# A change to a kernel

A Trainium2 kernel in raw Bass. Each change is traced through the code before it is run; then its result is given, and at the end why.

## The inputs

The reference program's inputs, by name, type and shape:

~~~text
x: float32 [64, 128, 128]
adj: float32 [64, 128, 128]
L0_gnn_W: float32 [128, 128]
L0_gnn_b: float32 [128]
L1_gnn_W1: float32 [128, 64]
L1_gnn_b1: float32 [128]
L1_gnn_W2: float32 [128, 128]
L1_gnn_b2: float32 [128]
L1_gnn_Wa: float32 [128, 128]
L1_gnn_Wd1: float32 [128, 128]
L1_gnn_bd1: float32 [128]
L1_gnn_Wd2: float32 [128, 128]
L1_gnn_bd2: float32 [128]
L2_gnn_W1: float32 [128, 128]
L2_gnn_b1: float32 [128]
L2_gnn_W2: float32 [128, 128]
L2_gnn_b2: float32 [128]
L2_gnn_W_ih: float32 [384, 128]
L2_gnn_W_hh: float32 [384, 128]
L2_gnn_b_ih: float32 [384]
L2_gnn_b_hh: float32 [384]
L3_gnn_W: float32 [256, 128]
L3_gnn_b: float32 [128]
~~~

## The kernel

This version passes the check below. Parts that the changes do not touch are left out, as marked.

~~~python
from contextlib import ExitStack
import numpy as np
import concourse.bass as bass
from concourse import mybir
F32 = mybir.dt.float32
BF16 = mybir.dt.bfloat16
I32 = mybir.dt.int32
ALU = mybir.AluOpType
ACT = mybir.ActivationFunctionType
AX = mybir.AxisListType
B, N, D = 64, 128, 128
NG = 64
GB = 4
G = B // GB
GC = GB * D
NS = 12
NS3 = 20
LATE = NS3 - NS
NR = -(-N // NS)
BPG = NS // 4
BPG3 = NS3 // 4
CC = 2 * GC
HC = GC
UNROLL = GB * BPG // 2
STEPS = G * UNROLL
NO_SLOT = 200.0
CUTOFF = 5.0
WIDTH = np.float32(CUTOFF) / np.float32(NG - 1)
COEFF = float(np.float32(-0.5) / (WIDTH * WIDTH))
LN2 = float(np.log(2.0))
SOFT_MAX = 20.0
EXP_MAX = float(np.exp(SOFT_MAX))
LN_EPS = 1e-5
DEG_EPS = 1e-8
WA, W1, W2, WD1, WD2, M1, M2, IH, HH = 0, 1, 2, 3, 4, 5, 6, 7, 10
NW = 13
WORK_SIZE = 12900
LOADS = 26
def due(value, base=0):
    return 0 if isinstance(value, int) and value <= 0 else value + base
def active(h, n):
    return not isinstance(h, int) or 0 <= h < n
def group_steps(eng, body, depth, head=6):
    for t in range(head):
        body(t, t % 2)
    with eng.Fori(0, (G - head) // 2) as i:
        for u in range(2):
            body(i * 2 + (head + u), u)
    for t in range(G, G + depth):
        body(t, t % 2)
def chunk_steps(eng, step, depth):
    for k in range(UNROLL):
        step(0, k, k)
    with eng.Fori(1, G) as m:
        for k in range(UNROLL):
            step(m, k, m * UNROLL + k)
    for k in range(depth):
        step(G, k, STEPS + k)
def graph_steps(eng, body, depth):
    for t in range(4):
        body(t, t % 2)
    with eng.Fori(0, (B - 4) // 2) as i:
        for u in range(2):
            body(i * 2 + (4 + u), u)
    for t in range(B, B + depth):
        body(t, t % 2)
def late_steps(eng, body):
    for t in range(8):
        body(t, t % 2, t % 4)
    with eng.Fori(0, (G - 8) // 4) as i:
        for k in range(4):
            body(i * 4 + (8 + k), k % 2, k)
    for t in range(G, G + 6):
        body(t, t % 2, t % 4)
def place(m, k):
    j = 2 * k
    return m * GB + j // BPG, 4 * (j % BPG), j % BPG == BPG - 1
def carries():
    side = [None] * UNROLL
    for k in reversed(range(UNROLL)):
        _, slot, split = place(0, k)
        if slot or split:
            after_ = side[k + 1] if k + 1 < UNROLL else None
            after_split = k > 0 and place(0, k - 1)[2]
            side[k] = 0 if split else 9 if after_ == 0 or after_split else 0
    return side
CARRY = carries()
def build(nc, io):
    ctx = ExitStack()
    with ctx:
        def sb(name, shape, dt=F32):
            return ctx.enter_context(nc.sbuf_tensor(name, shape, dt))
        def sem(name):
            return ctx.enter_context(nc.semaphore(name))
        X = sb("X", [128, B * D])
        AT = sb("AT", [128, B * N])
        YR = sb("YR", [128, 2, B * N])
        Y, R = YR[:, 0, :], YR[:, 1, :]
        RANK = sb("RANK", [128, B * N], BF16)
        IOTA = sb("IOTA", [128, (NS + 4) * N], BF16)
        WT = sb("WT", [128, NW, 128])
# ... lines 102 to 106 left out
        ones = sb("ones", [128, NG])
        onesb = sb("onesb", [128, 128], BF16)
        OV = sb("OV", [128, B])
        OVB = sb("OVB", [128, B], BF16)
        OFFE = sb("OFFE", [128, B])
        OFFI = sb("OFFI", [128, B])
        ACL = sb("ACL", [128, B * LATE])
        IOTAC = sb("IOTAC", [128, N])
        NEGC = sb("NEGC", [1, GC], BF16)
        CS = sb("CS", [128, LATE])
        B2R = sb("B2R", [128, N])
        ROWB = sb("ROWB", [128, 4, 128])
        COLB = sb("COLB", [128, 16])
        STAT = sb("STAT", [128, 3, B])
        STATB = sb("STATB", [128, 2, GB * 8 + 16])
        ONE = sb("ONE", [1, 128])
        MX = sb("MX", [128, 24])
        FLAG = sb("FLAG", [1, 8], I32)
        WORK = sb("WORK", [128, WORK_SIZE])
        PS = ctx.enter_context(nc.psum_tensor("PS", [128, 8 * 512], F32))
        acD = nc.dram_tensor("ac_slots", (NR * STEPS, 2, HC), F32, kind="Internal").ap()
# ... lines 128 to 131 left out
        offc = COLB[:, 10:11]
        bih, bhh = COLB[:, 4:7], COLB[:, 7:10]
        DEG, LNS, LNB = STAT[:, 0, :], STAT[:, 1, :], STAT[:, 2, :]
        def bank(k, n=1):
            return PS[:, k * 512:(k + n) * 512]
        class Carve:
            def __init__(self):
                self.at = 0
            def __call__(self, words, dt=F32):
                a = WORK[:, self.at:self.at + words]
                self.at += words
                assert self.at <= WORK_SIZE, self.at
                return a if dt == F32 else a.bitcast(dt)
        def gsl(t, k=GC):
            return bass.ds(t * k, k)
        def by4(ap):
            return ap.rearrange("p (b n) -> p b n", b=GB)
# ... lines 149 to 171 left out
        s_p2 = [sem(f"l0_{n}") for n in ("support", "support_copied", "out", "x", "xb")]
# ... lines 173 to 196 left out
        s_p6 = [sem(f"l2m_{n}") for n in ("ht", "htc", "m1", "m1c", "m2", "m2c", "msg", "msgc")]
        s_p8 = [sem(f"l2g_{n}") for n in ("rz", "n", "sig", "rh", "pre", "tanh", "dif", "zd", "new", "t", "x")]
# ... lines 199 to 204 left out
                                             "acc", "fold", "x")}
        s_out = sem("out_stored")
        s_flag = sem("flag_made")
        s_off = sem("late_offsets")
        s_ladj = [sem("late_adj0"), sem("late_adj1")]
        s_late = {n: sem(f"late_{n}") for n in (
            "edge", "ri", "rib", "ofb", "ag", "ags", "ma", "rk", "pa", "pa2", "z", "sm", "sq", "g", "rit", "ritc",
            "d1", "d", "pre", "gath", "acv", "acl", "ex", "mn", "ln", "sp", "wf", "m1", "m2", "y", "ya", "b2")}
        def leave_round(eng, r):
            eng.drain().then_inc(s_gen, 1)
            eng.wait_ge(s_gen, due(r * 5))
            eng.sem_inc(s_passed, 1)
        c = Carve()
        NATW = c(NW * 128).rearrange("p (w n) -> p w n", w=NW)
        W3N = c(256).rearrange("p (w n) -> p w n", w=2)
        ROWN = c(512)
        MLN2 = c(128)
        ADJ = [c(GC), c(GC)]
        MASK = [c(GC // 2, BF16), c(GC // 2, BF16)]
        SUMW2 = c(1)
        PINF = c(64)
        c = Carve()
        HB = [c(GC), c(GC)]
        TB = [c(GC), c(GC)]
        XB = [c(GC), c(GC)]
        UB = [c(GC), c(GC)]
        VB = [c(GC), c(GC)]
        RZ = [c(2 * GC), c(2 * GC)]
        NB_ = [c(GC), c(GC)]
        c = Carve()
        OH = [c(CC // 2, BF16), c(CC // 2, BF16)]
        PA = [c(CC), c(CC)]
        PA2 = [c(CC), c(CC)]
        ZC = c(HC)
        GA = [c(HC), c(HC)]
        SP = [c(CC), c(CC)]
        GS = [c(CC), c(CC)]
        HS = c(10 * N).rearrange("p (s i) -> p s i", i=N)
        YT = c(N)
        RF = [c(128) for _ in range(GB)]
        c = Carve()
        LADJ = [c(GC), c(GC)]
        RI = [c(GC) for _ in range(4)]
        RIT = [c(GC) for _ in range(4)]
        UPTO = c(GC)
        OFB = [c(GC // 2, BF16) for _ in range(2)]
        RIB = [c(GC // 2, BF16) for _ in range(2)]
        AGS = [c(GC), c(GC)]
        MA = [c(GC // 2, BF16) for _ in range(2)]
        LPA = [c(GC), c(GC)]
        LPA2 = [c(GC), c(GC)]
        LGA = c(GC)
        LSP = [c(GC), c(GC)]
        LM = c(GC)
        LD1 = c(GB * LATE)
        LD = [c(GB * LATE), c(GB * LATE)]
        c = Carve()
        OH3 = [c(NS3 * N // 2, BF16).rearrange("p (s i) -> p s i", i=N) for _ in range(2)]
        PARTS = [c(3 * D, BF16).rearrange("p (k w n) -> p k w n", k=3, w=2) for _ in range(2)]
        REM = [c(2 * D).rearrange("p (w n) -> p w n", w=2) for _ in range(2)]
        ACT_ = [c(N), c(N)]
        AC = [c(NS), c(NS)]
        ACC = [c(GC).rearrange("p (s o) -> p s o", o=D) for _ in range(2)]
        MSG = [[c(GC).rearrange("p (s o) -> p s o", o=D) for _ in range(BPG3 - 1)] for _ in range(2)]
        SHR = c(N // 2, BF16)
        SHV = c(1)
        IOTA3 = c(NS3 * N // 2, BF16).rearrange("p (s i) -> p s i", i=N)
        def spread(ap, b, split):
            if split:
                return ap[:, bass.ds(b * N, 2 * N)].rearrange("p (g a i) -> p g a i", g=2, a=1)\
                    .to_broadcast([128, 2, 4, N])
            return ap[:, gsl(b, N)].rearrange("p (a i) -> p a i", a=1).to_broadcast([128, 8, N])
        def spread_rank(b):
            return RANK[:, gsl(b, N)].rearrange("p (a i) -> p a i", a=1).to_broadcast([128, NS3, N])
        def slots_of(ap, split):
            return ap.rearrange("p (g s i) -> p g s i", g=2, i=N) if split else \
                ap.rearrange("p (s i) -> p s i", i=N)
        def general_rounds(eng, one_round, late, last_dma=False):
            many = eng.value_load(FLAG[0:1, 0:1], min_val=0, max_val=1)
            with eng.If(many > 0):
                with eng.Fori(1, NR) as r:
                    one_round(r)
                    if last_dma:
                        eng.wait_ge(s_acd, due((r + 1) * (16 * STEPS)))
                        eng.sem_inc(s_passed, 1)
                    leave_round(eng, r)
            with eng.Else():
                late_steps(eng, late)
        def slot_adj(v, b, s):
            return AC[v][:, s:s + 1] if s < NS else ACL[:, bass.ds(b * LATE + (s - NS), 1)]
        def g4(ap, q):
            return ap[:, q * N:(q + 1) * N]
        block = ctx.enter_context(nc.Block())
        @block.sync
        def _(sp):
            def load_adj(t, u):
                if not active(t, G):
                    return
                sp.wait_ge(s_deg, due(t - 1))
                sp.wait_ge(s_tp, due(t - 1))
                sp.dma_start(by4(ADJ[u]), io["adj"][bass.ds(t * GB, GB), :, :]
                             .rearrange("b i j -> i b j")).then_inc(s_adj[u], 16)
# ... lines 307 to 313 left out
            def save_ac(base):
                def step(m, k, t):
                    h = t - 1
                    if not active(h, STEPS):
                        return
                    sp.wait_ge(s_zc, due(h + 1, base))
                    sp.dma_start(acD[bass.ds(h + base, 1)].rearrange("c h w -> (c h) w"),
                                 ZC[0:NG + 1:NG, :]).then_inc(s_acd, 16)
                return step
# ... lines 323 to 326 left out
            def late(t, u, r4):
                if active(t, G):
                    sp.wait_ge(s_late["ag"], due(t - 1))
                    sp.dma_start(by4(LADJ[u]), io["adj"][bass.ds(t * GB, GB), :, :]
                                 .rearrange("b i j -> i b j")).then_inc(s_ladj[u], 16)
# ... lines 332 to 350 left out
                def load_ac(t, u):
                    if active(t, B):
                        sp.wait_ge(s_l3["act"], due(t - 1))
                        sp.dma_start(ACT_[u][0:NS, :], ac_rows[bass.ds(t, 1)].rearrange("a s i -> (a s) i"))\
                          .then_inc(s_l3[f"ac{u}"], 16)
# ... lines 356 to 358 left out
            for k in range(G):
                sp.dma_start(io["out"][k * GB:(k + 1) * GB].rearrange("b n d -> n b d"),
                             by4(X[:, k * GC:(k + 1) * GC])).then_inc(s_out, 16)
            sp.wait_ge(s_out, 16 * G)
        @block.gpsimd
        def _(pool):
            nc.gpsimd.memset(ident[:, :], 0.0).then_inc(s_gp, 1)
            nc.gpsimd.memset(identb[:, :], 0.0).then_inc(s_gp, 1)
            nc.gpsimd.memset(upto[:, :], 0.0).then_inc(s_gp, 1)
            nc.gpsimd.memset(ones[:, :], 1.0).then_inc(s_gp, 1)
            nc.gpsimd.memset(MLN2[:, :], -LN2).then_inc(s_gp, 1)
            nc.gpsimd.memset(PINF[:, :], -0.5).then_inc(s_gp, 1)
            nc.gpsimd.memset(MX[:, :], 0.0).then_inc(s_gp, 1)
            nc.gpsimd.memset(COLB[:, 11:16], -0.5).then_inc(s_gp, 1)
            nc.gpsimd.memset(ONE[:, :], 1.0).then_inc(s_gp, 1)
            nc.gpsimd.memset(onesb[:, :], 1.0).then_inc(s_gp, 1)
            pool.wait_ge(s_gp, 10)
            nc.gpsimd.affine_select(out=ident[:, :], in_=ident[:, :], compare_op=ALU.not_equal, fill=1.0,
# ... lines 377 to 400 left out
            pool.wait_ge(s_phase, 5)
            def ln_root(layer, add_bias=None):
                base = layer * G
                def step(t, u):
                    if active(t, G):
                        pool.wait_ge(s_var, due(t + 1, base))
                        v = LNS[:, bass.ds(t * GB, GB)]
                        nc.gpsimd.tensor_tensor(v, v, COLB[:, 11:15], ALU.pow).then_inc(s_rs, 1)
                    if add_bias is not None:
                        add_bias(t, u)
                return step
            def xb0(t, u):
                if active(t, G):
                    pool.wait_ge(s_p2[3], due(t - 1))
                    nc.gpsimd.tensor_tensor(by4(XB[u]), by4(X[:, gsl(t)]),
                                            ROWB[:, 0:1, :].to_broadcast([128, GB, 128]), ALU.add)\
                      .then_inc(s_p2[4], 1)
            group_steps(pool, ln_root(0, xb0), 0)
            pool.drain().then_inc(s_phase, 1)
            pool.wait_ge(s_phase, 10)
            group_steps(pool, ln_root(1), 0)
            pool.drain().then_inc(s_phase, 1)
            pool.wait_ge(s_phase, 15)
            def weigh(base, rbase):
                def step(m, k, t):
                    if not active(t, STEPS):
                        return
                    u = k % 2
                    b, slot, split = place(m, k)
                    if slot == 0 or split:
                        b2, q = (b + 1, 2 * k // BPG + 1) if split else (b, 2 * k // BPG)
                        pool.wait_ge(s_gp2, due((b2 - 3) * BPG, base * 2))
                        pool.sem_inc(s_passed, 1)
                        nc.gpsimd.tensor_copy(RF[q], R[:, gsl(b2, 128)]).then_inc(s_rf, 1)
                    pool.wait_ge(s_oh, due(t + 1, base))
                    pool.wait_ge(s_z, due(t - 1, base))
                    pool.sem_inc(s_passed, 1)
                    nc.gpsimd.tensor_tensor(slots_of(PA[u], split), slots_of(OH[u], split),
                                            spread(AT, b, split), ALU.mult).then_inc(s_pa, 1)
                    pool.wait_ge(s_pa, due(t + 1, base))
                    pool.wait_ge(s_gp2, due(2 * (t - 1), base * 2))
                    nc.gpsimd.tensor_tensor(PA2[u], PA[u], PA[u], ALU.mult).then_inc(s_pa2, 1)
                return step
            chunk_steps(pool, weigh(0, 0), 0)
            pool.drain().then_inc(s_phase, 1)
            pool.wait_ge(s_phase, 20)
            def late(t, u, r4):
                h = t - 3
                if active(h, G):
                    v = 1 - u
                    pool.wait_ge(s_late["pa"], due(h + 1))
                    pool.wait_ge(s_late["gath"], due(h - 1))
                    nc.gpsimd.tensor_tensor(LPA2[v], LPA[v], LPA[v], ALU.mult).then_inc(s_late["pa2"], 1)
                if active(t, G):
                    pool.wait_ge(s_late["edge"], due(2 * (t + 1)))
                    nc.gpsimd.tensor_tensor(RI[r4], RI[r4], UPTO, ALU.mult).then_inc(s_late["ri"], 1)
            general_rounds(pool, lambda r: chunk_steps(pool, weigh(r * STEPS, r * B), 0), late)
            pool.drain().then_inc(s_phase, 1)
            pool.wait_ge(s_phase, 25)
            def xb1(t, u):
                if active(t, G):
                    pool.wait_ge(s_p5[6], due(t - 1))
                    nc.gpsimd.tensor_tensor(by4(XB[u]), by4(X[:, gsl(t)]),
                                            ROWB[:, 1:2, :].to_broadcast([128, GB, 128]), ALU.add)\
                      .then_inc(s_p5[7], 1)
# ... lines 466 to 471 left out
            def blend(t, u):
                h = t - 1
                if active(h, G):
                    v = 1 - u
                    ht = R[:, gsl(h)]
                    pool.wait_ge(s_p8[5], due(h + 1))
                    pool.wait_ge(s_p8[9], due(h - 1))
                    nc.gpsimd.tensor_tensor(UB[v], ht, NB_[v], ALU.subtract).then_inc(s_p8[6], 1)
                    pool.wait_ge(s_p8[6], due(h + 1))
                    nc.gpsimd.tensor_tensor(UB[v], UB[v], RZ[v][:, GC:2 * GC], ALU.mult).then_inc(s_p8[7], 1)
                    pool.wait_ge(s_p8[7], due(h + 1))
                    nc.gpsimd.tensor_tensor(UB[v], UB[v], NB_[v], ALU.add).then_inc(s_p8[8], 1)
            group_steps(pool, blend, 1)
            pool.drain().then_inc(s_phase, 1)
# ... lines 486 to 496 left out
                def remainders(t, u):
                    if active(t, B):
                        y2 = YR[:, :, gsl(t, 128)]
                        pool.wait_ge(s_l3["c1"], due(t + 1))
                        pool.wait_ge(s_l3["c2"], due(t - 1))
                        pool.sem_inc(s_passed, 1)
                        nc.gpsimd.tensor_tensor(REM[u], y2, PARTS[u][:, 0], ALU.subtract).then_inc(s_l3["r1"], 1)
                        pool.wait_ge(s_l3["c2"], due(t + 1))
                        nc.gpsimd.tensor_tensor(PARTS[u][:, 2], REM[u], PARTS[u][:, 1], ALU.subtract)\
                          .then_inc(s_l3["c3"], 1)
# ... lines 507 to 574 left out
            def ln_shift(layer, t):
                dve.wait_ge(s_rs, due(t + 1, layer * G))
                dve.wait_ge(s_bn, due((t + 1) * (2 * GB + 1), layer * G * (2 * GB + 1)))
                v, s = LNS[:, bass.ds(t * GB, GB)], LNB[:, bass.ds(t * GB, GB)]
                if layer == 0:
                    nc.vector.tensor_tensor(v, v, DEG[:, bass.ds(t * GB, GB)], ALU.mult).then_inc(s_prep, 1)
                    dve.wait_ge(s_prep, due(t + 7))
                nc.vector.tensor_tensor(s, s, v, ALU.mult).then_inc(s_hu, 1)
# ... lines 583 to 601 left out
            def norm1(t, u):
                if active(t, G):
                    ln_stats(1, t, u)
                if active(t - 1, G):
                    ln_shift(1, t - 1)
# ... lines 607 to 609 left out
            def sum_slots(dst, lo, hi):
                return nc.vector.reduce_sum(dst, HS[:, lo:hi, :].rearrange("p s i -> p i s"), AX.X)
# ... lines 612 to 719 left out
                        nc.vector.tensor_scalar(MA[v], AGS[v], 0.0, None, ALU.not_equal).then_inc(s_late["ma"], 1)
# ... lines 721 to 730 left out
                        nc.vector.tensor_tensor(by4(RI[r4]), c_, lo, ALU.is_gt).then_inc(s_late["edge"], 1)
                        dve.wait_ge(s_late["ri"], due(t))
                        nc.vector.tensor_tensor(by4(UPTO), c_, hi, ALU.is_le).then_inc(s_late["edge"], 1)
# ... lines 734 to 755 left out
            def norm2(t, u):
                if active(t, G):
                    ln_stats(2, t, u)
                if active(t - 1, G):
                    ln_shift(2, t - 1)
                h = t - 4
                if active(h, G):
                    dve.wait_ge(s_p6[4], due(h + 1))
                    dve.wait_ge(s_p6[6], due(h - 1))
                    nc.vector.tensor_scalar(UB[u], bank(4 + u), 0.0, None, ALU.max).then_inc(s_p6[5], 1)
# ... lines 766 to 768 left out
            def gates(t, u):
                h = t - 1
                if active(t, G):
                    dve.wait_ge(s_p8[2], due(t + 1))
                    dve.wait_ge(s_p8[1], due(t + 1))
                    dve.wait_ge(s_p8[5], due(t - 1))
                    nc.vector.scalar_tensor_tensor(VB[u], bank(3), bhn, RZ[u][:, 0:GC], ALU.add, ALU.mult)\
                      .then_inc(s_p8[3], 1)
                    dve.wait_ge(s_p8[3], due(t + 1))
                    nc.vector.tensor_tensor(VB[u], VB[u], bank(2), ALU.add).then_inc(s_p8[4], 1)
                if active(h, G):
                    dve.wait_ge(s_p8[9], due(h + 1))
                    nc.vector.tensor_tensor(X[:, gsl(h)], bank(4 + (1 - u)), X[:, gsl(h)], ALU.add)\
                      .then_inc(s_p8[10], 1)
# ... lines 783 to 785 left out
            def norm3(t, u):
                if active(t, G):
                    ln_stats(3, t, u)
                if active(t - 1, G):
                    ln_shift(3, t - 1)
                h = t - 3
                if active(h, G):
                    dve.wait_ge(s_p9[2], due(h + 1))
                    pq = bank(4 if u else 6, 2).rearrange("p (b w n) -> p b w n", b=GB, w=2)
                    nc.vector.tensor_tensor(by4(Y[:, gsl(h)]), pq[:, :, 0, :],
                                            ROWB[:, 2:3, :].to_broadcast([128, GB, 128]), ALU.add)\
                      .then_inc(s_p9[3], 1)
# ... lines 798 to 901 left out
        def _(act):
# ... lines 903 to 926 left out
            def store_at(t, u):
                if active(t, G):
                    act.wait_ge(s_tp, due(t + 1))
                    nc.scalar.copy(AT[:, gsl(t)], bank(u)).then_inc(s_at, 1)
# ... lines 931 to 940 left out
            def ln_apply(layer, t, u, free_sem, per):
                act.wait_ge(s_hu, due(t + 1, layer * G))
                act.wait_ge(free_sem, due((t - 1) * per))
                for q in range(GB):
                    last = nc.scalar.activation(
                        HB[u][:, q * D:(q + 1) * D], X[:, bass.ds(t * GC + q * D, D)], ACT.Relu,
                        bias=LNB[:, bass.ds(t * GB + q, 1)], scale=LNS[:, bass.ds(t * GB + q, 1)])
                last.then_inc(s_h, 1)
            def layer0(t, u):
                if active(t - 1, G):
                    ln_apply(0, t - 1, 1 - u, s_p2[0], 1)
                h = t - 2
                if active(h, G):
                    act.wait_ge(s_p2[0], due(h + 1))
                    act.wait_ge(s_p2[2], due(h - 1))
                    nc.scalar.copy(TB[u], bank(u)).then_inc(s_p2[1], 1)
# ... lines 957 to 959 left out
            def into1(t, u):
                if active(t - 1, G):
                    ln_apply(1, t - 1, 1 - u, s_p3[0], 1)
                h = t - 2
                if active(h, G):
                    act.wait_ge(s_p3[0], due(h + 1))
                    act.wait_ge(s_p3[2], due(h - 1))
                    nc.scalar.copy(TB[u], bank(u)).then_inc(s_p3[1], 1)
                e = t - 3
                if active(e, G):
                    act.wait_ge(s_p3[2], due(e + 1))
                    nc.scalar.copy(R[:, gsl(e)], bank(2 + (1 - u))).then_inc(s_p3[3], 1)
            group_steps(act, into1, 3)
            act.drain().then_inc(s_phase, 1)
            act.wait_ge(s_phase, 15)
            def edges1(base):
                def step(m, k, t):
                    h = t - 1
                    if active(h, STEPS):
                        u = (k - 1) % 2
                        act.wait_ge(s_z, due(h + 1, base))
                        act.wait_ge(s_acd, due(h * 16, base * 16))
                        nc.scalar.copy(ZC, bank(0)).then_inc(s_zc, 1)
                        act.wait_ge(s_pre, due(h - 1, base))
                        nc.scalar.activation(GA[u], bank(0), ACT.Square, bias=offc).then_inc(s_sq, 1)
                        act.wait_ge(s_sq, due(h + 1, base))
                        nc.scalar.activation(GA[u], GA[u], ACT.Exp, scale=COEFF).then_inc(s_g, 1)
                    e = t - 2
                    if active(e, STEPS):
                        v = k % 2
                        act.wait_ge(s_hm, due(e - 1, base))
                        act.wait_ge(s_gp2, due(2 * e + 1, base * 2))
                        nc.scalar.copy(GS[v][:, 0:HC], bank(1)).then_inc(s_gc, 1)
                        act.wait_ge(s_pre, due(e + 1, base))
                        act.wait_ge(s_wf, due(e - 1, base))
                        nc.scalar.activation(SP[v], bank(2 if v == 0 else 6, 2), ACT.Exp, bias=b1c).then_inc(s_ex, 1)
                        act.wait_ge(s_gp2, due(2 * e + 2, base * 2))
                        nc.scalar.copy(GS[v][:, HC:CC], bank(1)).then_inc(s_gc, 1)
                        act.wait_ge(s_min, due(e + 1, base))
                        nc.scalar.activation(SP[v], SP[v], ACT.Ln, bias=1.0).then_inc(s_ln, 1)
                return step
            chunk_steps(act, edges1(0), 3)
            act.drain().then_inc(s_phase, 1)
            act.wait_ge(s_phase, 20)
            def late(t, u, r4):
                v = 1 - u
                if isinstance(t, int) and t == 0:
                    act.wait_ge(s_late["b2"], 2)
                    nc.scalar.copy(B2R[:, :], bank(7)[:, 0:N]).then_inc(s_late["b2"], 1)
                h = t - 4
                if active(h, G):
                    act.wait_ge(s_late["pre"], due(h + 1))
                    act.wait_ge(s_late["wf"], due(h - 1))
                    nc.scalar.activation(LSP[u], bank(4), ACT.Exp, bias=b1c).then_inc(s_late["ex"], 1)
                h = t - 1
                if active(h, G):
                    act.wait_ge(s_late["ag"], due(h + 1))
                    act.wait_ge(s_late["pa"], due(h - 1))
                    nc.scalar.copy(AGS[v], bank(0)).then_inc(s_late["ags"], 1)
                h = t - 4
                if active(h, G):
                    act.wait_ge(s_late["mn"], due(h + 1))
                    nc.scalar.activation(LSP[u], LSP[u], ACT.Ln, bias=1.0).then_inc(s_late["ln"], 1)
                h = t - 3
                if active(h, G):
                    act.wait_ge(s_late["z"], due(h + 1))
                    act.wait_ge(s_late["pre"], due(h))
                    nc.scalar.activation(LGA[0:NG, :], bank(3)[0:NG, :], ACT.Square, bias=offc[0:NG, :])\
                      .then_inc(s_late["sq"], 1)
                    act.wait_ge(s_late["sq"], due(h + 1))
                    nc.scalar.activation(LGA[0:NG, :], LGA[0:NG, :], ACT.Exp, scale=COEFF)\
                      .then_inc(s_late["g"], 1)
                    act.wait_ge(s_late["rit"], due(h + 1))
                    act.wait_ge(s_late["y"], due(h - 3))
                    nc.scalar.copy(RIT[(r4 - 3) % 4], bank(1)).then_inc(s_late["ritc"], 1)
                if active(t, G):
                    act.wait_ge(s_late["rk"], due(t - 1))
                    nc.scalar.copy(by4(OFB[u]), OFFE[:, bass.ds(t * GB, GB)].rearrange("p (g a) -> p g a", a=1)
                                   .to_broadcast([128, GB, N])).then_inc(s_late["ofb"], 1)
                    act.wait_ge(s_late["ri"], due(t + 1))
                    nc.scalar.copy(RIB[u], RI[r4]).then_inc(s_late["rib"], 1)
                h = t - 4
                if active(h, G):
                    act.wait_ge(s_late["acv"], due(h + 1))
                    nc.scalar.activation(ACL[:, gsl(h, GB * LATE)], bank(5)[:, 16:16 + GB * LATE], ACT.Relu)\
                      .then_inc(s_late["acl"], 1)
            general_rounds(act, lambda r: chunk_steps(act, edges1(r * STEPS), 3), late)
            act.drain().then_inc(s_phase, 1)
            act.wait_ge(s_phase, 25)
            def nodes1(t, u):
                if active(t, G):
                    act.wait_ge(s_p5[1], due(t + 1))
                    nc.scalar.activation(TB[u], TB[u], ACT.Exp).then_inc(s_p5[2], 1)
                    act.wait_ge(s_p5[2], due(t + 1))
                    nc.scalar.activation(TB[u], TB[u], ACT.Ln, bias=1.0).then_inc(s_p5[3], 1)
            group_steps(act, nodes1, 0)
            act.drain().then_inc(s_phase, 1)
            act.wait_ge(s_phase, 30)
            def messages(t, u):
# ... lines 1059 to 1062 left out
                if active(h, G):
                    act.wait_ge(s_p6[0], due(h + 1))
                    nc.scalar.copy(R[:, gsl(h)], bank(u)).then_inc(s_p6[1], 1)
                h = t - 3
                if active(h, G):
                    act.wait_ge(s_p6[2], due(h + 1))
                    act.wait_ge(s_p6[4], due(h - 1))
                    nc.scalar.activation(TB[v], bank(2 + v), ACT.Relu, bias=m1c).then_inc(s_p6[3], 1)
                h = t - 5
                if active(h, G):
# ... lines 1073 to 1076 left out
            act.wait_ge(s_phase, 35)
            def gates(t, u):
                if active(t, G):
                    act.wait_ge(s_p8[0], due(t + 1))
                    act.wait_ge(s_p8[8], due(t - 1))
                    for k in range(2):
                        last = nc.scalar.activation(RZ[u][:, k * GC:(k + 1) * GC], bank(k), ACT.Sigmoid,
                                                    bias=brz[:, k:k + 1])
                    last.then_inc(s_p8[2], 1)
                    act.wait_ge(s_p8[4], due(t + 1))
                    nc.scalar.activation(NB_[u], VB[u], ACT.Tanh, bias=bin_).then_inc(s_p8[5], 1)
            group_steps(act, gates, 0)
            act.drain().then_inc(s_phase, 1)
            act.wait_ge(s_phase, 40)
            def into3(t, u):
# ... lines 1092 to 1094 left out
                if active(h, G):
                    act.wait_ge(s_p9[0], due(h + 1))
                    act.wait_ge(s_p9[2], due(h - 1))
                    nc.scalar.copy(TB[u], bank(u)).then_inc(s_p9[1], 1)
                h = t - 3
                if active(h, G):
                    act.wait_ge(s_p9[3], due(h + 1))
                    pq = bank(4 if u else 6, 2).rearrange("p (b w n) -> p b w n", b=GB, w=2)
                    nc.scalar.copy(by4(R[:, gsl(h)]), pq[:, :, 1, :]).then_inc(s_p9[4], 1)
            group_steps(act, into3, 3)
            act.drain().then_inc(s_phase, 1)
# ... lines 1106 to 1109 left out
            with act.Else():
                def edges3(t, u):
                    if active(t, B):
                        act.wait_ge(s_l3["z"], due((t - 1) * BPG3))
                        nc.scalar.copy(PARTS[u][:, 0], YR[:, :, gsl(t, 128)]).then_inc(s_l3["c1"], 1)
                    h = t - 1
                    for kb in range(BPG3 - 1):
# ... lines 1117 to 1126 left out
                        if kb == 1 and active(t, B):
                            act.wait_ge(s_l3["r1"], due(t + 1))
                            nc.scalar.copy(PARTS[u][:, 1], REM[u]).then_inc(s_l3["c2"], 1)
                graph_steps(act, edges3, 1)
            act.drain().then_inc(s_phase, 1)
            act.wait_ge(s_phase, 50)
        @block.tensor
        def _(pe):
# ... lines 1135 to 1193 left out
            def transpose_h(v, out, ready, count):
                for q in range(GB):
                    last = nc.tensor.transpose(out[:, q * N:(q + 1) * N], HB[v][:, q * D:(q + 1) * D], ident[:, :])
                last.then_inc(ready, 1)
# ... lines 1198 to 1215 left out
            def edges1(base, rbase):
                def step(m, k, t):
                    h = t - 1
                    if active(h, STEPS):
# ... lines 1220 to 1222 left out
                        mm(PS[0:NG, 0:512], ones[:, :], PA[u][:, 0:HC], start=True, stop=True)
                        mm(PS[NG:128, 0:512], ones[:, :], PA[u][:, HC:CC], start=True, stop=True).then_inc(s_z, 1)
                    e = t - 2
                    if active(e, STEPS):
# ... lines 1227 to 1230 left out
                        def gather(q):
                            nb, nq = (b + 1, gq + 1) if split and q else (b, gq)
                            if (slot == 0 and q == 0) or (split and q):
                                pe.wait_ge(s_rf, due(nb + 1, rbase))
                            pe.wait_ge(s_gc, due(2 * e + q, base * 2))
                            mm(bank(1), RF[nq % GB], PA2[v][:, q * HC:(q + 1) * HC], start=True, stop=True)\
                                .then_inc(s_gp2, 1)
# ... lines 1238 to 1246 left out
                    def filters(q):
                        return mm(bank(4 + q), WT[:, W2, :], SP[(k - 3) % 2][:, q * HC:(q + 1) * HC],
                                  start=True, stop=True)
# ... lines 1250 to 1261 left out
            def late(t, u, r4):
# ... lines 1263 to 1266 left out
                    mm(PS[NG:128, 7 * 512:7 * 512 + N], ones[:, :], LM[:, 0:N], start=True, stop=True)\
                        .then_inc(s_late["b2"], 1)
                h = t - 4
                if active(h, G):
                    pe.wait_ge(s_late["g"], due(h + 1))
                    pe.wait_ge(s_late["sp"], due(h))
                    mm(bank(4), WT[0:NG, W1, :], LGA[0:NG, :], start=True, stop=True).then_inc(s_late["pre"], 1)
                h = t - 5
                if active(h, G):
                    pe.wait_ge(s_late["sp"], due(h + 1))
                    pe.wait_ge(s_late["b2"], 3)
                    pe.wait_ge(s_late["m1"], due(h))
                    for q in range(GB):
# ... lines 1280 to 1283 left out
                if active(h, G):
                    pe.wait_ge(s_late["m2"], due(h + 1))
                    pe.wait_ge(s_late["ritc"], due(min(h + 3, G) if isinstance(t, int) else h + 3))
                    for q in range(GB):
                        last = mm(g4(bank(1), q), g4(LM, q), g4(RIT[(r4 - 6) % 4], q), start=(q == 0), stop=True,
                                  skip_group_check=True)
                    last.then_inc(s_late["y"], 1)
                h = t - 3
                if active(h, G):
                    pe.wait_ge(s_late["pa"], due(h + 1))
                    pe.wait_ge(s_late["sq"], due(h))
                    mm(PS[0:NG, 3 * 512:4 * 512], ones[:, :], LPA[v], start=True, stop=True).then_inc(s_late["z"], 1)
                    pe.wait_ge(s_late["d"], due(h))
                    pe.wait_ge(s_late["acl"], due(h - 1))
                    for q in range(GB):
                        mm(bank(5)[:, q:q + 1], g4(LPA[v], q), ones[:, 0:1], start=(q == 0), stop=True,
                           skip_group_check=True)
                    for q in range(GB):
                        last = mm(bank(5)[:, GB + q:GB + q + 1], g4(RI[(r4 - 3) % 4], q),
                                  OFFE[:, bass.ds(h * GB + q, 1)], start=False, stop=True, skip_group_check=True)
                    last.then_inc(s_late["sm"], 1)
                h = t - 4
                if active(h, G):
                    pe.wait_ge(s_late["pa2"], due(h + 1))
                    pe.wait_ge(s_late["m2"], due(h))
                    for q in range(GB):
                        last = mm(g4(bank(6), q), g4(LPA2[u], q), R[:, bass.ds(h * GC + q * D, D)], start=(q == 0),
                                  stop=True, skip_group_check=True)
                    last.then_inc(s_late["gath"], 1)
                h = t - 2
                if active(h, G):
                    pe.wait_ge(s_late["ma"], due(h + 1))
                    pe.wait_ge(s_late["ofb"], due(h + 1))
                    pe.wait_ge(s_late["rib"], due(h + 1))
                    pe.wait_ge(s_late["pa"], due(h))
                    mm(bank(2), upto[:, :], MA[u], start=True, stop=True, skip_group_check=True)
                    mm(bank(2), onesb[0:1, :], NEGC[0:1, :], start=False, stop=True, skip_group_check=True)
                    for q in range(GB):
                        last = mm(g4(bank(2), q), g4(OFB[u], q), g4(RIB[u], q), start=False, stop=True,
                                  skip_group_check=True)
                    last.then_inc(s_late["rk"], 1)
                h = t - 1
                if active(h, G):
                    pe.wait_ge(s_ladj[v], (h - v) * 8 + 16)
                    pe.wait_ge(s_late["ri"], due(h + 1))
                    pe.wait_ge(s_late["ags"], due(h))
                    for q in range(GB):
                        last = mm(g4(bank(0), q), g4(LADJ[v], q), g4(RI[(r4 - 1) % 4], q), start=(q == 0), stop=True,
                                  skip_group_check=True)
                    last.then_inc(s_late["ag"], 1)
                h = t - 3
                if active(h, G):
                    pe.wait_ge(s_late["ya"], due(h - 2))
                    pe.wait_ge(s_late["ritc"], due(h))
                    for q in range(GB):
                        last = nc.tensor.transpose(g4(bank(1), q), g4(RI[(r4 - 3) % 4], q), ident[:, :])
                    last.then_inc(s_late["rit"], 1)
                h = t - 4
                if active(h, G):
                    pe.wait_ge(s_late["d"], due(min(h + 2, G) if isinstance(t, int) else h + 2))
                    pe.wait_ge(s_late["acl"], due(h))
                    pe.wait_ge(s_late["ritc"], due(h + 1))
                    for q in range(GB):
                        last = mm(bank(5)[:, 16 + q * LATE:16 + (q + 1) * LATE], g4(RIT[r4], q),
# ... lines 1348 to 1352 left out
            def nodes1(t, u):
                if active(t, G):
                    pe.wait_ge(s_p5[4], due(t - 1))
                    mm(bank(u), WT[:, WD1, :], Y[:, gsl(t)], start=True, stop=True).then_inc(s_p5[0], 1)
                h = t - 2
                if active(h, G):
                    pe.wait_ge(s_p5[4], due(h + 1))
                    pe.wait_ge(s_p5[6], due(h - 1))
                    for q in range(GB):
                        last = mm(bank(2 + u)[:, q * D:(q + 1) * D], TB[u][:, q * N:(q + 1) * N], WT[:, WD2, :],
                                  start=(q == 0), stop=True, skip_group_check=True)
                    last.then_inc(s_p5[5], 1)
# ... lines 1365 to 1367 left out
            def messages(t, u):
# ... lines 1369 to 1375 left out
                if active(h, G):
                    pe.wait_ge(s_p6[1], due(h + 1))
                    pe.wait_ge(s_p6[3], due(h - 1))
                    mm(bank(2 + v), WT[:, M1, :], R[:, gsl(h)], start=True, stop=True).then_inc(s_p6[2], 1)
                h = t - 4
                if active(h, G):
# ... lines 1382 to 1386 left out
                    mm(bank(4 + u), ONE[0:1, :], ROWB[0:1, 3:4, :].to_broadcast([1, GB, 128]), start=False, stop=True,
                       skip_group_check=True).then_inc(s_p6[4], 1)
                h = t - 5
                if active(h, G):
# ... lines 1391 to 1396 left out
            group_steps(pe, messages, 5, head=8)
            pe.drain().then_inc(s_phase, 1)
            pe.wait_ge(s_phase, 35)
            def gates(t, u):
                if active(t, G):
                    msg, ht = Y[:, gsl(t)], R[:, gsl(t)]
                    pe.wait_ge(s_p8[2], due(t))
                    for k in range(2):
                        mm(bank(k), WT[:, IH + k, :], msg, start=True, stop=False)
                        last = mm(bank(k), WT[:, HH + k, :], ht, start=False, stop=True)
                    last.then_inc(s_p8[0], 1)
                    pe.wait_ge(s_p8[4], due(t))
                    mm(bank(2), WT[:, IH + 2, :], msg, start=True, stop=True)
                    mm(bank(3), WT[:, HH + 2, :], ht, start=True, stop=True).then_inc(s_p8[1], 1)
                h = t - 1
                if active(h, G):
                    v = 1 - u
                    pe.wait_ge(s_p8[8], due(h + 1))
                    pe.wait_ge(s_p8[10], due(h - 1))
                    for q in range(GB):
                        last = nc.tensor.transpose(bank(4 + v)[:, q * N:(q + 1) * N],
                                                   UB[v][:, q * D:(q + 1) * D], ident[:, :])
                    last.then_inc(s_p8[9], 1)
            group_steps(pe, gates, 1)
            pe.drain().then_inc(s_phase, 1)
# ... lines 1422 to 1441 left out
            def slots(parts, oh, zb, kb):
                for k in range(3):
                    mm(zb, identb[:, :], parts[:, k, 0:1, :].to_broadcast([128, 4, D]), start=(k == 0), stop=True,
                       skip_group_check=True)
                for q in range(4):
                    for k in range(3):
                        last = mm(zb[:, q * D:(q + 1) * D], oh[:, kb * 4 + q, :], parts[:, k, 1, :],
                                  start=False, stop=True, skip_group_check=True)
                return last
# ... lines 1451 to 1487 left out
_INS = ['x', 'adj', 'L0_gnn_W', 'L0_gnn_b', 'L1_gnn_W1', 'L1_gnn_b1', 'L1_gnn_W2', 'L1_gnn_b2', 'L1_gnn_Wa',
        'L1_gnn_Wd1', 'L1_gnn_bd1', 'L1_gnn_Wd2', 'L1_gnn_bd2', 'L2_gnn_W1', 'L2_gnn_b1', 'L2_gnn_W2',
        'L2_gnn_b2', 'L2_gnn_W_ih', 'L2_gnn_W_hh', 'L2_gnn_b_ih', 'L2_gnn_b_hh', 'L3_gnn_W', 'L3_gnn_b']
def kernel(**inputs):
# ... lines 1492 to 1495 left out
    for name in _INS:
        a = np.ascontiguousarray(inputs[name])
        arrays[name + "_dram"] = a
        io[name] = nc.dram_tensor(name + "_dram", a.shape, mybir.dt.from_np(a.dtype), kind="ExternalInput").ap()
    io["out"] = nc.dram_tensor("out_dram", (B, N, D), F32, kind="ExternalOutput").ap()
# ... lines 1501 to 1504 left out
~~~

## The check

Each version is built for the chip and then run in the instruction-level simulator with its race detector on. The run must end, and the outputs must be finite and agree with the reference within bounds. A version can fail by a data race, a semaphore race, a deadlock, NaN or inf, wrong values, a read of memory that it has not written, or a refusal by the build. The simulator fills memory that was never written with NaN and refuses most reads of bytes that still belong to an earlier tile. The race detector takes semaphore waits and drains, with what follows from them, as order. Queue order serves between TensorE's matmuls and transposes, except in the row-tile case below; on another engine it does not order a compute instruction's write after an earlier compute instruction's read, whatever the distance. It also counts as data races, when nothing orders them, two engines on one PSUM bank and 32-partition quadrant, reads included; two matmuls from different row tiles of one tiling mode into one bank and quadrant; and two Pool instructions in which different Q7 cores both read or both write the same 16 partitions, the cores being counted from each operand's start partition. A wait on an engine's compute instruction covers its earlier compute instructions. Most reads of SBUF or PSUM bytes last written under another tensor's name are refused, padding included.

## Change 1, to the kernel above

~~~diff
--- before.py
+++ after.py
@@ -208,7 +208,7 @@
         s_off = sem("late_offsets")
         s_ladj = [sem("late_adj0"), sem("late_adj1")]
         s_late = {n: sem(f"late_{n}") for n in (
-            "edge", "ri", "rib", "ofb", "ag", "ags", "ma", "rk", "pa", "pa2", "z", "sm", "sq", "g", "rit", "ritc",
+            "edge", "ri", "rio", "ag", "ags", "ma", "rk", "pa", "pa2", "z", "sm", "sq", "g", "rit", "ritc",
             "d1", "d", "pre", "gath", "acv", "acl", "ex", "mn", "ln", "sp", "wf", "m1", "m2", "y", "ya", "b2")}
         def leave_round(eng, r):
             eng.drain().then_inc(s_gen, 1)
@@ -247,13 +247,12 @@
         RI = [c(GC) for _ in range(4)]
         RIT = [c(GC) for _ in range(4)]
         UPTO = c(GC)
-        OFB = [c(GC // 2, BF16) for _ in range(2)]
-        RIB = [c(GC // 2, BF16) for _ in range(2)]
+        RIO = [c(GC // 2, BF16) for _ in range(4)]
         AGS = [c(GC), c(GC)]
         MA = [c(GC // 2, BF16) for _ in range(2)]
         LPA = [c(GC), c(GC)]
         LPA2 = [c(GC), c(GC)]
-        LGA = c(GC)
+        LGA = c(GC // 2)
         LSP = [c(GC), c(GC)]
         LM = c(GC)
         LD1 = c(GB * LATE)
@@ -410,12 +409,13 @@
                         add_bias(t, u)
                 return step
             def xb0(t, u):
-                if active(t, G):
-                    pool.wait_ge(s_p2[3], due(t - 1))
-                    nc.gpsimd.tensor_tensor(by4(XB[u]), by4(X[:, gsl(t)]),
+                h = t - 2
+                if active(h, G):
+                    pool.wait_ge(s_p2[3], due(h - 1))
+                    nc.gpsimd.tensor_tensor(by4(XB[u]), by4(X[:, gsl(h)]),
                                             ROWB[:, 0:1, :].to_broadcast([128, GB, 128]), ALU.add)\
                       .then_inc(s_p2[4], 1)
-            group_steps(pool, ln_root(0, xb0), 0)
+            group_steps(pool, ln_root(0, xb0), 2)
             pool.drain().then_inc(s_phase, 1)
             pool.wait_ge(s_phase, 10)
             group_steps(pool, ln_root(1), 0)
@@ -454,6 +454,11 @@
                 if active(t, G):
                     pool.wait_ge(s_late["edge"], due(2 * (t + 1)))
                     nc.gpsimd.tensor_tensor(RI[r4], RI[r4], UPTO, ALU.mult).then_inc(s_late["ri"], 1)
+                    pool.wait_ge(s_late["ri"], due(t + 1))
+                    pool.wait_ge(s_late["sm"], due(t - 3))
+                    nc.gpsimd.tensor_tensor(by4(RIO[r4]), by4(RI[r4]), OFFE[:, bass.ds(t * GB, GB)]
+                                            .rearrange("p (g a) -> p g a", a=1).to_broadcast([128, GB, N]),
+                                            ALU.mult).then_inc(s_late["rio"], 1)
             general_rounds(pool, lambda r: chunk_steps(pool, weigh(r * STEPS, r * B), 0), late)
             pool.drain().then_inc(s_phase, 1)
             pool.wait_ge(s_phase, 25)
@@ -1024,20 +1029,14 @@
                 if active(h, G):
                     act.wait_ge(s_late["z"], due(h + 1))
                     act.wait_ge(s_late["pre"], due(h))
-                    nc.scalar.activation(LGA[0:NG, :], bank(3)[0:NG, :], ACT.Square, bias=offc[0:NG, :])\
+                    nc.scalar.activation(LGA, bank(3)[:, 0:GC // 2], ACT.Square, bias=offc)\
                       .then_inc(s_late["sq"], 1)
                     act.wait_ge(s_late["sq"], due(h + 1))
-                    nc.scalar.activation(LGA[0:NG, :], LGA[0:NG, :], ACT.Exp, scale=COEFF)\
+                    nc.scalar.activation(LGA, LGA, ACT.Exp, scale=COEFF)\
                       .then_inc(s_late["g"], 1)
                     act.wait_ge(s_late["rit"], due(h + 1))
                     act.wait_ge(s_late["y"], due(h - 3))
                     nc.scalar.copy(RIT[(r4 - 3) % 4], bank(1)).then_inc(s_late["ritc"], 1)
-                if active(t, G):
-                    act.wait_ge(s_late["rk"], due(t - 1))
-                    nc.scalar.copy(by4(OFB[u]), OFFE[:, bass.ds(t * GB, GB)].rearrange("p (g a) -> p g a", a=1)
-                                   .to_broadcast([128, GB, N])).then_inc(s_late["ofb"], 1)
-                    act.wait_ge(s_late["ri"], due(t + 1))
-                    nc.scalar.copy(RIB[u], RI[r4]).then_inc(s_late["rib"], 1)
                 h = t - 4
                 if active(h, G):
                     act.wait_ge(s_late["acv"], due(h + 1))
@@ -1080,7 +1079,7 @@
                     act.wait_ge(s_p8[0], due(t + 1))
                     act.wait_ge(s_p8[8], due(t - 1))
                     for k in range(2):
-                        last = nc.scalar.activation(RZ[u][:, k * GC:(k + 1) * GC], bank(k), ACT.Sigmoid,
+                        last = nc.scalar.activation(RZ[u][:, k * GC:(k + 1) * GC], bank(6 * u + k), ACT.Sigmoid,
                                                     bias=brz[:, k:k + 1])
                     last.then_inc(s_p8[2], 1)
                     act.wait_ge(s_p8[4], due(t + 1))
@@ -1270,7 +1269,10 @@
                 if active(h, G):
                     pe.wait_ge(s_late["g"], due(h + 1))
                     pe.wait_ge(s_late["sp"], due(h))
-                    mm(bank(4), WT[0:NG, W1, :], LGA[0:NG, :], start=True, stop=True).then_inc(s_late["pre"], 1)
+                    for k in range(2):
+                        last = mm(bank(4)[:, k * GC // 2:(k + 1) * GC // 2], WT[k * NG:(k + 1) * NG, W1, :],
+                                  LGA[k * NG:(k + 1) * NG, :], start=(k == 0), stop=True, skip_group_check=True)
+                    last.then_inc(s_late["pre"], 1)
                 h = t - 5
                 if active(h, G):
                     pe.wait_ge(s_late["sp"], due(h + 1))
@@ -1292,15 +1294,17 @@
                 if active(h, G):
                     pe.wait_ge(s_late["pa"], due(h + 1))
                     pe.wait_ge(s_late["sq"], due(h))
-                    mm(PS[0:NG, 3 * 512:4 * 512], ones[:, :], LPA[v], start=True, stop=True).then_inc(s_late["z"], 1)
+                    mm(bank(3)[0:NG, 0:GC // 2], ones[:, :], LPA[v][:, 0:GC // 2], start=True, stop=True)
+                    mm(bank(3)[NG:128, 0:GC // 2], ones[:, :], LPA[v][:, GC // 2:GC], start=True, stop=True)\
+                        .then_inc(s_late["z"], 1)
                     pe.wait_ge(s_late["d"], due(h))
                     pe.wait_ge(s_late["acl"], due(h - 1))
                     for q in range(GB):
                         mm(bank(5)[:, q:q + 1], g4(LPA[v], q), ones[:, 0:1], start=(q == 0), stop=True,
                            skip_group_check=True)
                     for q in range(GB):
-                        last = mm(bank(5)[:, GB + q:GB + q + 1], g4(RI[(r4 - 3) % 4], q),
-                                  OFFE[:, bass.ds(h * GB + q, 1)], start=False, stop=True, skip_group_check=True)
+                        last = mm(bank(5)[:, GB + q:GB + q + 1], g4(RIO[(r4 - 3) % 4], q), onesb[:, 0:1],
+                                  start=False, stop=True, skip_group_check=True)
                     last.then_inc(s_late["sm"], 1)
                 h = t - 4
                 if active(h, G):
@@ -1313,15 +1317,12 @@
                 h = t - 2
                 if active(h, G):
                     pe.wait_ge(s_late["ma"], due(h + 1))
-                    pe.wait_ge(s_late["ofb"], due(h + 1))
-                    pe.wait_ge(s_late["rib"], due(h + 1))
+                    pe.wait_ge(s_late["rio"], due(h + 1))
                     pe.wait_ge(s_late["pa"], due(h))
                     mm(bank(2), upto[:, :], MA[u], start=True, stop=True, skip_group_check=True)
                     mm(bank(2), onesb[0:1, :], NEGC[0:1, :], start=False, stop=True, skip_group_check=True)
-                    for q in range(GB):
-                        last = mm(g4(bank(2), q), g4(OFB[u], q), g4(RIB[u], q), start=False, stop=True,
-                                  skip_group_check=True)
-                    last.then_inc(s_late["rk"], 1)
+                    mm(bank(2), onesb[:, :], RIO[(r4 - 2) % 4], start=False, stop=True, skip_group_check=True)\
+                        .then_inc(s_late["rk"], 1)
                 h = t - 1
                 if active(h, G):
                     pe.wait_ge(s_ladj[v], (h - v) * 8 + 16)
@@ -1400,10 +1401,10 @@
             def gates(t, u):
                 if active(t, G):
                     msg, ht = Y[:, gsl(t)], R[:, gsl(t)]
-                    pe.wait_ge(s_p8[2], due(t))
+                    pe.wait_ge(s_p8[2], due(t - 1))
                     for k in range(2):
-                        mm(bank(k), WT[:, IH + k, :], msg, start=True, stop=False)
-                        last = mm(bank(k), WT[:, HH + k, :], ht, start=False, stop=True)
+                        mm(bank(6 * u + k), WT[:, IH + k, :], msg, start=True, stop=False)
+                        last = mm(bank(6 * u + k), WT[:, HH + k, :], ht, start=False, stop=True)
                     last.then_inc(s_p8[0], 1)
                     pe.wait_ge(s_p8[4], due(t))
                     mm(bank(2), WT[:, IH + 2, :], msg, start=True, stop=True)
~~~

### Trace

**Step 1. Hunks in order.**
- `s_late`: names "rib" and "ofb" go, "rio" comes.
- WORK: OFB and RIB (2 × 256 words each) become `RIO`, four of 256. `LGA` shrinks from 512 to 256 words.
- `xb0`: works on h = t - 2, and the loop depth becomes 2. It touches XB, X, s_p2[3] and s_p2[4].
- Pool `late`: adds RIO[r4] = RI[r4] * OFFE, with waits on "ri" and "sm".
- - ACT `late`: Square and Exp use 128 partitions × 256 columns; only Square reads bank 3. The OFB and RIB copies and their waits are removed.
- ACT `gates`: reads bank 6*u + k.
- PE `late` pre: one matmul into bank 4 becomes two, from partition halves of WT and LGA.
- PE `late` z: two half matmuls into bank 3. The "sm" matmuls use RIO and onesb.
- PE `late` rk: four matmuls become one, with onesb against RIO.
- PE `gates`: banks 6*u + k, and the s_p8[2] wait loosens to t - 1.

**Step 2. Names and space.** Old: 2·256 + 2·256 = 1024 words; new RIO: 4·256 = 1024. LGA gives back 256, so the carve shrinks. In the printed lines nothing still names OFB, RIB, "ofb" or "rib". DVE's `late` is partly left out, so nothing is claimed for it.

**Step 3. xb0.** G = 16. At t = 0 and 1, h is negative and inactive. At t = 2, h = 0: `due(-1)` is 0, XB[0]. In the loop t = 6..15, so h = 4..13. At t = 16 and 17, h = 14 and 15, while `ln_root` is inactive. That is 16 increments. XB[u] keeps the parity of h, and s_p2[3] ≥ h - 1 means that x(h - 2), the slot's last user, is done.

Can it deadlock? Pool step t asks for x(t - 4) after having issued rs(t). DVE's step t needs rs(t - 1), by `ln_shift`. A cycle would need DVE to make x(h) six or more steps behind; ACT copies support at t - 2, so the x update should follow at about t - 3 or t - 4. DVE's own line is left out. No cycle shows in the printed code.

**Step 4. Pool RIO.** Operands: RI fp32 and OFFE fp32 broadcast, output bf16, all in SBUF from partition 0, so legal on Pool. Its input RI[r4] comes from the Pool instruction just before; `pool.wait_ge(s_late["ri"], due(t + 1))` orders that.

Overwriting RIO[r4] at t needs group t - 4's readers gone. Those are rk (PE step t - 2) and sm (PE step t - 1). `sm ≥ t - 3` means groups 0..t-4 have finished, and rk of that group is earlier on PE. At t = 4 the wait is sm ≥ 1. PE issues sm(0) at step 3, which asks for pa(0), rio(0) through rk, and other older work, nothing of Pool step 4. No cycle.

Does DVE overwrite RI[r4] while Pool reads it? At step t - 1 DVE does `dve.wait_ge(s_late["ri"], due(t))`, with its own t smaller by one, so ri(t - 2) is complete; a wait on Pool covers its earlier instructions, including the RIO of t - 4. Ordered.

Is OFFE written first? The removed ACT copy read it after phase 20 and "b2" ≥ 2. Pool has phase 20 and DVE's "edge". The writer of OFFE is left out, so that point is not settled further.

**Step 5. rk and sm arithmetic.** Old rk: sum over k of OFFE[k]·RI[k, n], the same for each output row. New: ones times (RI·OFFE), the same sum over 512 columns in one matmul. The bank was begun by `mm(bank(2), upto[:, :], MA[u], start=True...)` over all 512 columns, so start=False adds. PE waits rio ≥ h + 1 where it used to wait for ofb and rib.

For sm: lhsT = RIO with a column of ones gives sum over k of RI[k, m]·OFFE[k], as before. OFFE is rounded to bf16 here, where sm used fp32. RI appears to select a compact slot below 128, and integers to 256 are exact in bf16. Since rk already used bf16 offsets, a value fault is not indicated.

**Step 6. z into bank 3.** `ones` is [128, 64]. The first matmul writes partitions 0..63, columns 0..255; the second writes 64..127, the same columns. Both contract over 128 rows, so they share a row tile and differ in column tile. Each start=True clears only its own quadrants. The Trainium skill's PSUM page says that different column tiles may share a bank on disjoint partitions. ACT then reads all 128 partitions, all written; "z" is on the second matmul, and "sq" ≥ h guards the overwrite. `offc` already serves 128 partitions in edges1. This closes.

**Step 7. pre into bank 4.** For k = 0: lhsT `WT[0:64, W1, :]`, rhs `LGA[0:64, :]`, output `bank(4)[:, 0:256]`. For k = 1: lhsT `WT[64:128, W1, :]`, rhs `LGA[64:128, :]`, output `bank(4)[:, 256:512]`.

Contraction is 64 rows in each. The row position follows the operands' start partitions, 0 and 64, so these are two row tiles of the same 64-row tiling. Each has 128 output columns, hence all four quadrants of bank 4. Columns 0..255 and 256..511 of fp32 are bytes 0..1023 and 1024..2047 of one 2 KiB bank.

Does anything order them? Between the two there is no wait: the loop body is a bare `last = mm(...)`, and the increment of "pre" follows the second. Does queue order serve? Not here: the Trainium skill's PSUM page says that different row tiles may not access the same bank at the same time and that software must synchronise them. Disjoint columns do not help, since the collision goes by bank and quadrant. The check names this pair as a data race.

It occurs first for h = 0 at t = 4, and for every group after. Before the change one matmul from rows 0..63 wrote the bank, so nothing could pair with it there.

Is the late path run at all? It is the Else arm of `many > 0`; if the input has many slots the general rounds run instead. FLAG comes from the data and its computation is left out. The late pipeline is evidently the main path.

**Step 8. LGA reuse.** Square(h) overwrites LGA after pre ≥ h, attached to the second pre matmul, so both are done. Whether WT[64:128, W1] is filled is left out; edges1 is partly hidden as well.

**Step 9. gates.** u = 0 uses banks 0 and 1; u = 1 uses 6 and 7. Transposes use 4 and 5, the n parts 2 and 3. At t = 2 PE waits s_p8[2] ≥ 1, so ACT has read banks 0 and 1 of t = 0. At t = 15 it waits for 14, covering t = 13's banks 6 and 7. Banks 2 and 3 keep s_p8[4] ≥ t. Disjoint.

**Step 10. Weighing.** The gate banks, RIO, z and xb0 hold on the printed lines. The two pre matmuls come from row tiles 0 and 64 with no order between them and share bank 4 and all its quadrants in every group. The forecast is a data race reported at that pair; the only escape is the late arm not being taken.

Verdict before the run: it fails with a data race (chance of passing: 4 in 100).

### Result

The version failed with a data race.

~~~text
PsumBankConflict: PSUM bank conflict (core 0): PE WRITE(PS) and the earlier PE WRITE(PS) both use PSUM bank 4, partitions 0-31, and nothing orders them: the earlier instruction is PE instruction #1219 and engine PE is only synchronized with PE instructions through #1214. PSUM collision: two Tensor Engine matmuls from different row tiles (stationary operands at SBUF partitions 0 and 64, tiling mode 64x128) write the same PSUM bank quadrant (partitions 0-127 and 0-127) without ordering. The PE array runs different row tiles of one tiling mode concurrently; on trn2 this is NRT error 1004 (PSUM_COLLISION) at 4 or more fp32 columns per matmul and silently wrong sums at 1-2 columns.
Prior Instruction I-8642 :  PE Matmult wait:S[late_sp]>=0 out=[dt.float32@PS_set+2048:[[4096, 128], [1, 256]]] in=[dt.float32@WORK_set+10240:[[12900, 64], [1, 256]], dt.float32@WT_set+128:[[1664, 64], [1, 128]]] start_tensor_calc=True stop_tensor_calc=True tile_size=(64, 128) tile_position=(0, 0) 
Current Instruction I-8643 :  PE Matmult out=[dt.float32@PS_set+2304:[[4096, 128], [1, 256]]] in=[dt.float32@WORK_set+835840:[[12900, 64], [1, 256]], dt.float32@WT_set+106624:[[1664, 64], [1, 128]]] start_tensor_calc=False stop_tensor_calc=True tile_size=(64, 128) tile_position=(64, 0)  update:S[late_pre]++1
~~~

## Trying a fix

Step 7 found this pair. I-8642 at tile_position (0, 0) and I-8643 at (64, 0) both write bank 4; only I-8643 updates late_pre. The repair makes the second matmul wait for the first's completion. The new z matmuls share one row tile and need nothing.

~~~diff
--- before.py
+++ after.py
@@ -210,5 +210,5 @@
         s_late = {n: sem(f"late_{n}") for n in (
             "edge", "ri", "rio", "ag", "ags", "ma", "rk", "pa", "pa2", "z", "sm", "sq", "g", "rit", "ritc",
-            "d1", "d", "pre", "gath", "acv", "acl", "ex", "mn", "ln", "sp", "wf", "m1", "m2", "y", "ya", "b2")}
+            "d1", "d", "pre0", "pre", "gath", "acv", "acl", "ex", "mn", "ln", "sp", "wf", "m1", "m2", "y", "ya", "b2")}
         def leave_round(eng, r):
             eng.drain().then_inc(s_gen, 1)
@@ -1270,8 +1270,9 @@
                     pe.wait_ge(s_late["g"], due(h + 1))
                     pe.wait_ge(s_late["sp"], due(h))
-                    for k in range(2):
-                        last = mm(bank(4)[:, k * GC // 2:(k + 1) * GC // 2], WT[k * NG:(k + 1) * NG, W1, :],
-                                  LGA[k * NG:(k + 1) * NG, :], start=(k == 0), stop=True, skip_group_check=True)
-                    last.then_inc(s_late["pre"], 1)
+                    mm(bank(4)[:, 0:GC // 2], WT[0:NG, W1, :], LGA[0:NG, :], start=True, stop=True,
+                       skip_group_check=True).then_inc(s_late["pre0"], 1)
+                    pe.wait_ge(s_late["pre0"], due(h + 1))
+                    mm(bank(4)[:, GC // 2:GC], WT[NG:128, W1, :], LGA[NG:128, :], start=False, stop=True,
+                       skip_group_check=True).then_inc(s_late["pre"], 1)
                 h = t - 5
                 if active(h, G):
~~~

The first half increments "pre0" once per group and PE waits for h + 1 before the second half, so the row tiles cannot overlap. The wait needs only an instruction already issued, so it adds no cycle. "pre" still rises once per group, and the semaphore total only returns to that of the original kernel. What remains is a hidden fault: WT[64:128, W1] is likely filled, and the late DVE lines are left out. A pass is likely. Chance of passing: 84 in 100.

The patched version passed the check.

The run confirms the wait on "pre0" and, in the simulator, the likely reading of left-out code that `WT[64:128, W1]` is filled. The patched version was not run on a chip. The patch cures the fault: the second half starts only after the first completes. It gives up the overlap of those two matmuls, and keeps both halves and the halved `LGA`. The pass covers the hunks together; none was tested alone.

## Why change 1 failed

The deciding rule is that different row tiles of one tiling mode need a semaphore wait or a drain between their writes to one PSUM bank and quadrant. The check and the Trainium skill's PSUM page both go by bank and quadrant, so disjoint columns do not help. Before the change a single matmul wrote all 512 columns of the bank for each group, so it had no partner.

A chip would be harmed: the skill page reports error 1004 at four or more fp32 columns per matmul, and these write 256. That was not run here.

The trace in hindsight. The forecast before the change's run was right, and step 7 decided it. Step 2's space count also holds.

Step 3 leaned on DVE's left-out x update, step 4 on OFFE's left-out writer, and step 8 left open whether the upper half of W1 is filled. Step 7's doubt whether the late arm runs is settled: the message shows late_sp and late_pre. The patched version keeps RIO, the `xb0` shift, the gate banks, the split z and both halves of "pre", and it passed, so those doubts are settled for the simulator.

To carry over. When two matmuls write one PSUM bank and quadrant, check the start partitions of their SBUF operands: different row tiles of one tiling mode need a wait or a drain between them, even on disjoint columns. Splitting one matmul over its contraction rows can make such a pair.
